# A change to a kernel

A Trainium2 kernel in raw Bass. Each change is traced through the code before it is run; then its result is given, and at the end why.

## The kernel

This version passes the check below. Parts that the changes do not touch are left out, as marked.

~~~python
from contextlib import ExitStack
import concourse.bass as bass
from concourse import mybir
P = 128
TILES = 8
SLOTS = 4
GROUP = P * TILES
WIN = 2 * P
F32 = mybir.dt.float32
BF16 = mybir.dt.bfloat16
FP8 = mybir.dt.float8e4
I32 = mybir.dt.int32
# ... lines 13 to 20 left out
CAP = 32
QB4 = P // CAP
NSRC = (18, 16, 16, 16, 16, 16)
NTILE = (18, 16, 16, 16, 16, 17)
OVR = 1
def build(nc, x, src, dst, edge_attr, edge_weight, W1, b1, W2, b2, W3, b3, L2_W, L2_b,
          L3_W, L3_b, gamma, beta, out):
    N, D = x.shape
# ... lines 29 to 32 left out
    NB = -(-N // P)
    NFULL = N // P
    NREST = N - NFULL * P
    GFULL = E // GROUP
    EREST = E - GFULL * GROUP
    TP = EREST // TILES
    NG = -(-E // GROUP)
# ... lines 40 to 44 left out
    NGRP = -(-NB // QB4)
    NSB = NB + 1
    SLOTW = NGRP * NSB
    NBATCH = len(NSRC)
    FIRST_TILE = [sum(NTILE[:b]) for b in range(NBATCH)]
    G_COLS = [n * P // 4 for n in NSRC]
    BATCH_COLS = [g + n * P // 2 for g, n in zip(G_COLS, NTILE)]
    BATCH_AT = [sum(BATCH_COLS[:b]) for b in range(NBATCH)]
    ROW_COLS = sum(BATCH_COLS)
    KEYS = 2 * NB
    ctx = ExitStack()
    with ctx:
# ... lines 57 to 67 left out
            def local(name):
                if name not in names:
                    names[name] = held.enter_context(nc.semaphore(name))
                return names[name]
# ... lines 72 to 74 left out
        wslot = sb("wslot", [P, SLOTW])
# ... lines 76 to 87 left out
        ov_rows = sb("ov_rows", [P, OVR, D])
# ... lines 89 to 99 left out
        A_END = 30144
        assert A_MSG + SLOTS * TILES * D <= A_END
        arena = sb("arena", [P, A_END])
        def part(at, n, dt=F32):
            return arena[:, at:at + n] if dt == F32 else arena[:, at:at + n].bitcast(dt)
# ... lines 105 to 116 left out
        src_lo = sb("src_lo", [P, NG + 1, TILES])
        src_hi = sb("src_hi", [P, NG + 1, TILES])
# ... lines 119 to 126 left out
        banks = pb("banks", [P, 8, 512])
# ... lines 128 to 130 left out
        table = nc.dram_tensor("node_table", (NB * P, D), F32).ap()
        table_v = table.rearrange("(p b) f -> p b f", p=P)
        in_order = nc.dram_tensor("node_rows", ((NB + 1) * P, D), F32).ap()
        gs = nc.dram_tensor("onehots", (NGRP * P, ROW_COLS), F32).ap()
# ... lines 135 to 325 left out
        CHUNKS = -(-NG * TILES // P)
# ... lines 327 to 345 left out
        held, local = stage()
# ... lines 347 to 352 left out
        with nc.Block() as block:
# ... lines 354 to 402 left out
            def _(act):
                act.wait_ge(hi_turned, 1)
                for c in range(0, CHUNKS, 4):
                    n, rows = min(4, CHUNKS - c), min(P, NG * TILES - c * P)
# ... lines 407 to 418 left out
        with nc.Block() as block:
# ... lines 420 to 432 left out
            def _(dve):
# ... lines 434 to 447 left out
                def turn(t, last):
                    for j in range(4):
                        g = t * 4 + j
                        if j < 3:
                            make(g + 1, t, j + 1)
                        elif not last:
                            make(g + 1, t + 1, 0)
                        weight(g, j)
# ... lines 456 to 522 left out
            def _(pool):
                pool.sem_inc(cell_kept, 2)
                with pool.Fori(0, NT4) as t:
                    for j in range(4):
# ... lines 527 to 529 left out
                        here = in_cell[:, bass.ds(blk, 2)]
# ... lines 531 to 624 left out
        def aggregate_block(weighted):
            TG = SLOTS
            turns = NG // TG
            idx_ready, hot_ready, gathered, summed = (slot_sems(f"agg_{n}") for n in ("idx", "onehot", "gathered", "summed"))
            step, window, taken, added, scaled, high, rest, middle, parts_ready = (
                sem(f"agg_{n}") for n in ("step", "window", "slot_taken", "added", "scaled", "high", "rest", "middle", "parts"))
            nstep = 2 if weighted else 1
            with nc.Block() as block:
                def at(t, j):
# ... lines 634 to 654 left out
                def _(pool):
# ... lines 656 to 660 left out
                    def gather(u, k):
                        pool.indirect_dma_start(
                            out=msg[:, u, k, :], out_offset=None, in_=table,
                            in_offset=bass.IndirectOffsetOnAxis(ap=idx[:, u, k:k + 1], axis=0),
                        ).then_inc(gathered[u], 16)
# ... lines 666 to 671 left out
                def _(dve):
# ... lines 673 to 688 left out
                    def add_sums(t, j):
                        l, u, n = at(t, j)
                        blk = dve.value_load(base_blk[0:1, bass.ds(l, 1)], min_val=0, max_val=NB - 1)
                        here = acc[:, bass.ds(blk * D, 2 * D)].rearrange("p (a f) -> p a f", a=2)
# ... lines 693 to 734 left out
        def count_sources():
            keys = onehot_b[:, 0, :, 0:2 * P].rearrange("p k (a e) -> p k a e", a=2)
            held, local = stage()
# ... lines 738 to 760 left out
        accD_raw = arena[:, 0:NGRP * QB4 * D]
        accD = accD_raw[:, 0:NB * D].rearrange("p (b f) -> p b f", f=D)
# ... lines 763 to 790 left out
        def place_slots():
            held, local = stage()
# ... lines 793 to 801 left out
            with nc.Block() as block:
# ... lines 803 to 819 left out
                def _(dve):
# ... lines 821 to 837 left out
                    def add_slots(g, u):
                        blk = dve.value_load(base_blk[0:1, bass.ds(g, 1)], min_val=0, max_val=NB - 1)
                        here = slots[:, bass.ds(blk * NSB, NSB)]
                        dve.wait_ge(summed, g + 3)
                        dve.wait_ge(placed, g + 3)
                        nc.vector.tensor_tensor(here, here, banks[:, u, 0:NSB], ALU.add).then_inc(placed, 1)
# ... lines 844 to 851 left out
                    def turn(g, u, more):
                        if more:
                            make_rows(g + 2, u)
                        add_slots(g, u)
                        if more:
                            make_values(g + 2, u)
                            make_tiles(g + 2, u)
# ... lines 859 to 888 left out
            with nc.Block() as block:
                def move(eng, v):
                    n = 0
                    for q in range(QB4):
                        rows = slice(q * CAP, (q + 1) * CAP)
                        for h in range(2):
                            frm = slots_v[(v * 2 + h) * CAP:(v * 2 + h + 1) * CAP, :, :, :]
                            to = plane[v * 2 + h].rearrange("p (d s) -> p d s", s=NSB)[rows, :, :]
                            if h == 0:
                                eng.dma_start(to, frm[:, :, q, :]).then_inc(moved, 16)
                            elif q:
                                eng.dma_start(to, frm[:, :, q - 1, :]).then_inc(moved, 16)
                            else:
                                eng.dma_start(to[:, 1:NGRP, :], frm[:, 0:NGRP - 1, QB4 - 1, :]).then_inc(moved, 16)
# ... lines 903 to 911 left out
                def _(dve):
                    nc.vector.memset(plane[1][0:CAP, 0:NSB], 0.0).then_inc(m_zero, 1)
                    nc.vector.memset(plane[3][0:CAP, 0:NSB], 0.0).then_inc(m_zero, 1)
# ... lines 915 to 919 left out
                    dve.wait_ge(moved, 16 * 4 * QB4)
# ... lines 921 to 967 left out
            with nc.Block() as block:
                @block.vector
                def _(dve):
                    nc.vector.memset(degrees, 0.0).then_inc(deg_zero, 1)
                    with dve.Fori(0, NGRP) as d:
                        for b in range(NBATCH):
                            at = bass.ds(d * NSB + FIRST_TILE[b], NTILE[b])
# ... lines 975 to 977 left out
                            by_tile_inner(src_tiles(b), lo_b[:, at]).then_inc(src_hot, 1)
                            if b != ACT_B:
                                dve.wait_ge(sent[b], d * 16 + 16)
                                by_tile_outer(s_part(b), dst_b[:, at]).then_inc(s_hot, 1)
# ... lines 982 to 984 left out
                def _(pe):
# ... lines 986 to 988 left out
                    with pe.Fori(0, NGRP) as d:
                        for b in range(NBATCH):
                            pe.wait_ge(src_hot, d * NBATCH + (b + 1))
                            pe.wait_ge(g_kept, d * NBATCH + (b + 1))
                            for i in range(NSRC[b]):
                                s = FIRST_TILE[b] + i
                                nc.tensor.matmul(degrees[:, s:s + 1], src_tiles(b)[:, :, i], ones_b[:, 0:1], start=False, stop=True,
                                                 skip_group_check=True)
                            if NTILE[b] > NSRC[b]:
                                nc.tensor.matmul(degrees, src_tiles(b)[:, :, NSRC[b]], hi_hot, start=False, stop=True, skip_group_check=True)
                            for i in range(NSRC[b]):
# ... lines 1000 to 1002 left out
                def _(act):
                    act.sem_inc(s_hot_a, 1)
                    with act.Fori(0, NGRP) as d:
                        act.wait_ge(s_hot_a, d + 1)
                        act.sem_inc(sent_seen, 1)
                        nc.scalar.activation(neg_key, dst_key[:, bass.ds(d * NSB + FIRST_TILE[ACT_B], NTILE[ACT_B])], ACT.Copy, scale=-1.0).then_inc(negated, 1)
                        act.wait_ge(negated, d + 1)
                        act.sem_inc(sent_seen, 1)
                        for b in range(NBATCH):
                            for i in range(b * 3, min(b * 3 + 3, NTILE[ACT_B])):
# ... lines 1013 to 1017 left out
                            g_part = packed[:, BATCH_AT[b]:BATCH_AT[b] + G_COLS[b]].bitcast(FP8)
                            for i in range(0, NSRC[b], 8):
                                n = min(8, NSRC[b] - i)
                                m = nc.scalar.copy(g_part[:, i * P:(i + n) * P], turned[b % 2][:, i * P:(i + n) * P], saturate=True)
                            m.then_inc(g_kept, 1)
                        act.wait_ge(s_far, d * NBATCH + NBATCH)
                        act.sem_inc(sent_seen, 1)
                        nc.scalar.activation(s_part(ACT_B), far, ACT.Relu, bias=1.0, scale=-1.0).then_inc(s_hot_a, 1)
                @block.sync
                def _(sp):
                    for b in range(NBATCH):
                        sp.sem_inc(sent[b], 16)
                    with sp.Fori(0, NGRP) as d:
                        for b in range(NBATCH):
                            sp.wait_ge(g_kept, d * NBATCH + (b + 3))
                            sp.sem_inc(both_seen, 1)
                            if b == ACT_B:
                                sp.wait_ge(s_hot_a, d + 2)
                            else:
                                sp.wait_ge(s_hot, d * (NBATCH - 1) + (b + 1))
                            sp.sem_inc(both_seen, 1)
                            sp.dma_start(gs[bass.ds(d * P, P), BATCH_AT[b]:BATCH_AT[b] + BATCH_COLS[b]],
                                         packed[:, BATCH_AT[b]:BATCH_AT[b] + BATCH_COLS[b]]).then_inc(sent[b], 16)
                    for b in range(NBATCH):
                        sp.wait_ge(sent[b], 16 * NGRP + 16)
# ... lines 1043 to 1065 stand in the diff
            rest_low, rest_top = (x_rest.bitcast(BF16).rearrange("p (n two) -> p n two", two=2)[:, :, i] for i in range(2))
            acc_top = accD_raw.bitcast(BF16).rearrange("p (n two) -> p n two", two=2)[:, :, 1]
# ... lines 1068 to 1145 stand in the diff
                        here = accD_raw[:, bass.ds(d * (QB4 * D), QB4 * D)].rearrange("p (q f) -> p q f", q=QB4)
                        start = frm[:, bass.ds(d * (QB4 * D), QB4 * D)].rearrange("p (q f) -> p q f", q=QB4)
                        sums = group_sums[:, :].rearrange("p (q f) -> p q f", q=QB4)[:, :, SUM_PARTS[c]]
                        if c == 0:
                            pool.wait_ge(evac, g + 2)
# ... lines 1151 to 1166 stand in the diff
                        nc.gpsimd.tensor_copy(idx_now[:, 0:1], idx_ov[:, bass.ds(d, 1)]).then_inc(ov_picked, 1)
                    def gather_overflow(g, h):
                        if h:
                            pool.wait_ge(x_stored, 32 * h)
                            pool.sem_inc(ov_seen, 1)
                        pool.wait_ge(ov_done, g + OVR)
                        pool.sem_inc(ov_seen, 1)
                        pool.wait_ge(ov_picked, g + 1)
                        pool.sem_inc(ov_seen, 1)
                        pool.indirect_dma_start(
                            out=ov_rows[:, 0, :], out_offset=None, in_=table,
                            in_offset=bass.IndirectOffsetOnAxis(ap=idx_now[:, 0:1], axis=0),
                        ).then_inc(ov_in, 16)
# ... lines 1180 to 1205 stand in the diff
                    nc.gpsimd.tensor_copy(idx_now[:, 0:1], idx_ov[:, 0:1]).then_inc(ov_picked, 1)
                    for h in range(hops):
                        turn(h * NGRP, 0, h)
                        with pool.Fori(1, NGRP) as d:
                            turn(d + h * NGRP, d, h)
                @block.vector
                def _(dve):
                    def split_x(b):
# ... lines 1214 to 1309 stand in the diff
                spmm(x_raw, accD_raw, 1)
            with nc.Else():
                aggregate_all(False)
        start_hop()
        with nc.If(fast_ok == 1):
            place_slots()
            with nc.Block() as block:
                @block.vector
                def _(dve):
                    nc.vector.memset(accD_raw[:, NB * D:NGRP * QB4 * D], 0.0)
            spmm(xc_raw, f01_raw, HOPS)
            with nc.Block() as block:
                @block.vector
                def _(dve):
                    nc.vector.tensor_copy(fcur, accD)
        with nc.Else():
            with nc.Fori(0, HOPS):
                aggregate_all(True)
                end_hop()
            count_sources()
        x_again, x_in_again = sem("x_again"), sem("x_in_again")
        with nc.Block() as block:
            @block.vector
            def _(dve):
# ... lines 1334 to 1336 left out
                nc.vector.memset(wslot[:, :], 1.0)
# ... lines 1338 to 1344 left out
        def layernorm(x, y, to):
            step, sq, rt = sem("ln_step"), sem("ln_squared"), sem("ln_root")
            with nc.Block() as block:
                @block.vector
                def _(dve):
# ... lines 1350 to 1355 left out
                    link(nc.vector.tensor_tensor(to, x, y, ALU.add))
                    link(nc.vector.tensor_reduce(s1[:, :], to, AX, ALU.add))
# ... lines 1358 to 1366 left out
                def _(act):
                    act.wait_ge(step, 4)
                    nc.scalar.activation(tmp[:, :, :], to, ACT.Square).then_inc(sq, 1)
# ... lines 1370 to 1373 left out
        def store_both(frm):
            s, r = sem("table_stored_again"), sem("rows_stored")
            with nc.Block() as block:
                @block.sync
                def _(sp):
                    sp.dma_start(table_v, frm).then_inc(s, 16)
# ... lines 1380 to 1385 left out
        def store_table(frm):
            s = sem("table_stored_again")
            with nc.Block() as block:
                @block.sync
                def _(sp):
                    sp.dma_start(table_v, frm).then_inc(s, 16)
# ... lines 1392 to 1395 left out
        HD = D + 1
# ... lines 1397 to 1399 left out
        AT = SLOTS * TILES * KS
        HT = AT + SLOTS * TILES * DE
        rows = f01_raw[:, 0:AT].rearrange("p (u k f) -> p u k f", u=SLOTS, k=TILES)
# ... lines 1403 to 1409 left out
        hot = l1_part(SLOTS * TILES * P // 2, BF16).rearrange("p (u k n) -> p u k n", u=SLOTS, k=TILES)
# ... lines 1411 to 1415 left out
        rest = l1_part(2 * TILES * D).rearrange("p (q k f) -> p q k f", q=2, k=TILES)
# ... lines 1417 to 1434 left out
        gathered, attr_in, dst_in, xwin_in, idx_ready = (slot_sems(f"l1_{n}") for n in ("gathered", "attr", "dst", "xwin", "idx"))
# ... lines 1436 to 1449 left out
        def half_steps(eng, step, looped, last):
            def turn(q0, g0, t0):
                for i in range(QT):
                    step(i, lambda lag: (q0(i - lag), g0((i - lag) // 2), t0((i - lag) // QT)))
# ... lines 1454 to 1466 left out
        with nc.Fori(0, sweeps1):
            with nc.Block() as block:
                @block.sync
                def _(sp):
# ... lines 1471 to 1474 left out
                    def load_xwin(g, u, free):
                        at = sp.value_load(first_at[0:1, bass.ds(g, 1)], min_val=0, max_val=NB * P - 1)
                        when(sp, transposed, free)
                        sp.dma_start(xwin[:, u, :], in_order[bass.ds(at, P), :]).then_inc(xwin_in[u], 16)
# ... lines 1479 to 1493 left out
                    for u in range(SLOTS):
                        g = (NT - 1) * SLOTS + u
                        at, p = (g, P) if g < GFULL else (g, TP) if g == GFULL and TP else (0, P if GFULL else TP)
# ... lines 1497 to 1500 left out
                def _(pool):
                    with pool.Fori(0, NT) as t:
                        for u in range(SLOTS):
# ... lines 1504 to 1506 left out
                            for k in range(TILES):
# ... lines 1508 to 1510 left out
                                ).then_inc(gathered[u], 16)
                @block.scalar
                def _(act):
                    def set_indices(g, u):
                        nc.scalar.copy(idx[:, u, :], src_i[:, bass.ds(g, 1), :].rearrange("p a k -> p (a k)")).then_inc(idx_ready[u], 1)
                    for u in range(SLOTS):
                        set_indices(u, u)
                    def step(i, at):
                        q3, g3, q2, g2, q1, (q, g, t) = at(L_MAP)[0], at(L_MAP)[1], at(L_LIN2)[0], at(L_LIN2)[1], at(L_LIN1)[0], at(0)
                        now, w, r = i % 2, (i - L_MAP) // 2 % NPARTS, (i - L_MAP) // 2 % 2
                        if live(q3) and now:
                            when(act, mapped, g3 + 1)
                            when(act, summed, g3 - (NPARTS - 1))
                            nc.scalar.copy(parts[:, w, :, 0:D], psM).then_inc(hi_ready, 1)
# ... lines 1525 to 1528 left out
                        if live(q3) and now:
                            when(act, rest_ready, g3 + 1)
                            nc.scalar.copy(parts[:, w, :, HD:HD + D], rest[:, r, :, :]).then_inc(mid_ready, 1)
# ... lines 1532 to 1535 left out
                        if live(q):
                            when(act, transposed, q + (FREE + 1))
                            when(act, lin1, q - 1)
                            nc.scalar.copy(rowsT[:, now, :], psT2[now]).then_inc(rowsT_ready, 1)
# ... lines 1540 to 1543 left out
                def _(dve):
# ... lines 1545 to 1588 left out
                    def step(i, at):
# ... lines 1590 to 1605 left out
                        if live(done[0]) and now:
# ... lines 1607 to 1611 left out
                            here = acc[:, bass.ds(blk * HD, 2 * HD)].rearrange("p (a f) -> p a f", a=2)
# ... lines 1613 to 1726 left out
        def between_sums():
            held, local = stage()
# ... lines 1729 to 1744 left out
            with nc.Block() as block:
                @block.vector
                def _(dve):
                    n = [0]
                    def done(ins):
# ... lines 1750 to 1836 left out
                def _(pe):
                    def turn(i):
                        which, c = JOBS[i]
                        at = (tmp, xc)[which]
                        pe.wait_ge(given, i + 1)
                        if i >= 2:
                            pe.wait_ge(kept, i - 1)
                        for k in range(PAIRS):
                            b = c * CB + 2 * k
                            m = nc.tensor.transpose(banks[0:2 * D, 2 * (i % 2) + k // 4, k % 4 * P:(k % 4 + 1) * P],
                                                    at[:, b:b + 2, :].rearrange("p b f -> p (b f)"), ident[:, :])
                        m.then_inc(turned, 1)
# ... lines 1849 to 1907 left out
        store = sem("out_stored")
# ... lines 1909 to 1917 left out
def kernel(**inputs):
# ... lines 1919 to 1924 left out
    for name in _INS:
        a = np.ascontiguousarray(inputs[name])
        arrays[f"in_{name}"] = a
        args.append(nc.dram_tensor(f"in_{name}", a.shape, mb.dt.from_np(a.dtype), kind="ExternalInput").ap())
# ... lines 1929 to 1931 left out
~~~

## The check

Each version is built for the chip and then run in the instruction-level simulator with its race detector on. The run must end, and the outputs must be finite and agree with the reference within bounds. A version can fail by a data race, a semaphore race, a deadlock, NaN or inf, wrong values, a read of memory that it has not written, or a refusal by the build. The simulator fills memory that was never written with NaN and refuses most reads of bytes that still belong to an earlier tile. The race detector takes semaphore waits and drains, with what follows from them, as order. Queue order serves between TensorE's matmuls and transposes, except in the row-tile case below; on another engine it does not order a compute instruction's write after an earlier compute instruction's read, whatever the distance. It also counts as data races, when nothing orders them, two engines on one PSUM bank and 32-partition quadrant, reads included; two matmuls from different row tiles of one tiling mode into one bank and quadrant; and two Pool instructions in which different Q7 cores both read or both write the same 16 partitions, the cores being counted from each operand's start partition. A wait on an engine's compute instruction covers its earlier compute instructions. Most reads of SBUF or PSUM bytes last written under another tensor's name are refused, padding included.

## Change 1, to the kernel above

~~~diff
--- before.py
+++ after.py
@@ -1043,23 +1043,38 @@
             clear([negated, s_far, s_hot_a, deg_zero, sent_seen, both_seen, src_hot, turned_done, g_kept, s_hot, *sent])
             held.close()
         group_sums = sb("group_sums", [P, QB4 * 3 * D])
-        MT = max(NTILE)
         PW = 3 * D // 2
         x_rest = part(4800, 4800)
         next_rest = part(9600, 4800)
         MP_AT, RING_AT = 14400, 19776
-        mp = part(MP_AT, 3 * MT * PW).rearrange("p (r t w) -> p r t w", r=3, t=MT)
-        mp_b = part(MP_AT, 3 * MT * PW, BF16).rearrange("p (r t w) -> p r t w", r=3, t=MT)
-        mp_rest = mp[:, :, :, D // 2:PW]
-        mp_high = mp_b[:, :, :, 0:D]
-        mp_low, mp_mid = (mp_b[:, :, :, D + i:3 * D:2] for i in range(2))
-        ring = [part(RING_AT + b * max(BATCH_COLS), BATCH_COLS[b]) for b in range(NBATCH)]
-        assert MP_AT + 3 * MT * PW <= RING_AT and RING_AT + NBATCH * max(BATCH_COLS) <= A_END
+        FIRST, SECOND = range(NBATCH // 2), range(NBATCH // 2, NBATCH)
+        assert NBATCH % 2 == 0 and NTILE[2] * PW <= (NG + 1) * TILES and NTILE[3] * PW <= (NG + 1) * TILES
+        mp_words, mp_at = [], MP_AT
+        for b in range(NBATCH):
+            words = NTILE[b] * PW
+            if b in (2, 3):
+                mp_words.append((src_lo, src_hi)[b - 2].rearrange("p g k -> p (g k)")[:, 0:words])
+            else:
+                mp_words.append(part(mp_at, words))
+                mp_at += words
+        assert mp_at <= RING_AT
+        mp = [w.rearrange("p (t w) -> p t w", w=PW) for w in mp_words]
+        mp_b = [w.bitcast(BF16).rearrange("p (t w) -> p t w", w=2 * PW) for w in mp_words]
+        mp_rest = [m[:, :, D // 2:PW] for m in mp]
+        mp_high = [m[:, :, 0:D] for m in mp_b]
+        mp_low, mp_mid = ([m[:, :, D + i:3 * D:2] for m in mp_b] for i in range(2))
+        S_COLS = [n * P // 2 for n in NTILE]
+        G_AT = [RING_AT + sum(G_COLS[:b]) for b in range(NBATCH)]
+        S_AT = [RING_AT + sum(G_COLS) + sum(S_COLS[:b]) for b in range(NBATCH)]
+        g_ring = [part(G_AT[b], G_COLS[b], FP8) for b in range(NBATCH)]
+        s_ring = [part(S_AT[b], S_COLS[b], BF16) for b in range(NBATCH)]
+        assert RING_AT + ROW_COLS <= A_END
         SUM_PARTS = (slice(0, D), slice(D, 3 * D, 2), slice(D + 1, 3 * D, 2))
-        X_AHEAD = 2
+        X_AHEAD = NBATCH // 2
         LATE = NBATCH - 1
         EARLY_GROUPS = -(-FIRST_TILE[LATE] // QB4)
-        assert EARLY_GROUPS < NGRP - 3
+        LAST_TILE = (NGRP - 1) * QB4
+        assert EARLY_GROUPS < NGRP - 3 and LAST_TILE > FIRST_TILE[LATE]
         def spmm(x_raw, frm, hops):
             held, local = stage()
             x_top = x_raw.bitcast(BF16).rearrange("p (n two) -> p n two", two=2)[:, :, 1]
@@ -1068,78 +1083,103 @@
             next_low, next_top = (next_rest.bitcast(BF16).rearrange("p (n two) -> p n two", two=2)[:, :, i] for i in range(2))
             x_resting, x_ready, x_stored, x_moved, rest_moved, next_resting, next_split = (
                 local(f"mul_{n}") for n in ("x_rest", "x_ready", "x_stored", "x_moved", "rest_moved", "next_rest", "next_split"))
-            last_added, added_up, add_seen, top_seen, top_done, slot_seen, ov_seen, g_seen, ov_picked, g_done, s_done, m_done, r_done, lo_done, evac, ov_done, move_seen, split_seen = (
-                local(f"mul_{n}") for n in ("last_added", "added_up", "add_seen", "top_seen", "top_done", "slot_seen", "overflow_seen", "gather_seen", "overflow_picked", "gathered", "scattered", "weighted", "rest", "low", "evacuated", "overflow", "move_seen", "split_seen"))
-            ring_in = [local(f"mul_ring_in{b}") for b in range(NBATCH)]
+            last_added, added_up, add_seen, top_seen, top_done, slot_seen, ov_seen, g_seen, ov_picked, g_done, s_done, m_done, evac, ov_done, move_seen = (
+                local(f"mul_{n}") for n in ("last_added", "added_up", "add_seen", "top_seen", "top_done", "slot_seen", "overflow_seen", "gather_seen", "overflow_picked", "gathered", "scattered", "weighted", "evacuated", "overflow", "move_seen"))
+            g_in, s_in, r_done, lo_done = ([local(f"mul_{n}{b}") for b in range(NBATCH)] for n in ("gather_in", "scatter_in", "rest", "low"))
             ov_in = local("mul_ov_in")
             def batch(b):
                 return slice(FIRST_TILE[b] * D, (FIRST_TILE[b] + NSRC[b]) * D)
-            def bank_tiles(b, h):
-                n = NTILE[b] - NSRC[b] if h == 1 else 0
+            before_last = slice(FIRST_TILE[LATE] * D, LAST_TILE * D)
+            last_rows = slice(LAST_TILE * D, NB * D)
+            MOVES = NBATCH + 1
+            def half_tiles(b, i):
+                n = NTILE[b] - NSRC[b] if i == 1 else 0
                 per = NSRC[b] // 2
-                return slice(h * per, h * per + per + n), banks[:, 2 * (b % 2) + h, 0:(per + n) * D].rearrange("p (t f) -> p t f", f=D)
+                return slice(i * per, i * per + per + n), banks[:, 2 * (b % 2) + i, 0:(per + n) * D].rearrange("p (t f) -> p t f", f=D)
             with nc.Block() as block:
                 @block.sync
                 def _(sp):
-                    def fetch(g, d, b):
+                    def fetch_gather(g, d, b):
                         if not isinstance(g, int) or g > 0:
-                            sp.wait_ge(s_done, g * NBATCH + (b - NBATCH + 1 + 3))
+                            sp.wait_ge(g_done, g * (2 * NBATCH) + (2 * b + 2 - 2 * NBATCH))
                             sp.sem_inc(slot_seen, 1)
-                        sp.dma_start(ring[b], gs[bass.ds(d * P, P), BATCH_AT[b]:BATCH_AT[b] + BATCH_COLS[b]]).then_inc(ring_in[b], 16)
-                    def store(h, first, last, groups):
+                        sp.dma_start(g_ring[b].bitcast(F32), gs[bass.ds(d * P, P), BATCH_AT[b]:BATCH_AT[b] + G_COLS[b]]).then_inc(g_in[b], 16)
+                    def fetch_scatter(g, d, b):
+                        if not isinstance(g, int) or g > 0:
+                            sp.wait_ge(s_done, g * NBATCH + (b + 1 - NBATCH))
+                            sp.sem_inc(slot_seen, 1)
+                        sp.dma_start(s_ring[b].bitcast(F32), gs[bass.ds(d * P, P), BATCH_AT[b] + G_COLS[b]:BATCH_AT[b] + BATCH_COLS[b]]).then_inc(s_in[b], 16)
+                    def turn(g, d, before):
+                        for b in FIRST:
+                            fetch_gather(g, d, b)
+                        if before is not None:
+                            for b in SECOND:
+                                fetch_scatter(g - 1, before, b)
+                        for b in SECOND:
+                            fetch_gather(g, d, b)
+                        for b in FIRST:
+                            fetch_scatter(g, d, b)
+                    def store_early(h):
                         sp.wait_ge(ov_in, 16 * h * NGRP)
                         sp.sem_inc(slot_seen, 1)
-                        sp.wait_ge(added_up, 3 * ((h - 1) * NGRP + groups + 1))
+                        sp.wait_ge(added_up, 3 * h * NGRP)
                         sp.sem_inc(slot_seen, 1)
-                        sp.dma_start(table_v[:, first:last, :], accD[:, first:last, :]).then_inc(x_stored, 16)
+                        sp.dma_start(table_v[:, 0:LAST_TILE, :], accD[:, 0:LAST_TILE, :]).then_inc(x_stored, 16)
                     for h in range(hops):
-                        for b in range(NBATCH):
-                            fetch(h * NGRP, 0, b)
-                            if h and b == 1:
-                                store(h, 0, FIRST_TILE[LATE], EARLY_GROUPS)
-                        for b in range(NBATCH):
-                            fetch(h * NGRP + 1, 1, b)
+                        turn(h * NGRP, 0, NGRP - 1 if h else None)
+                        if h:
+                            store_early(h)
+                        turn(h * NGRP + 1, 1, 0)
                         with sp.Fori(2, NGRP) as d:
-                            for b in range(NBATCH):
-                                fetch(d + h * NGRP, d, b)
+                            turn(d + h * NGRP, d, d - 1)
+                    for b in SECOND:
+                        fetch_scatter(hops * NGRP - 1, NGRP - 1, b)
                 @block.scalar
                 def _(act):
                     def copy_sums(g):
-                        act.wait_ge(s_done, g * NBATCH + 3)
-                        act.wait_ge(added_up, g * 3)
+                        act.wait_ge(s_done, g * NBATCH + NBATCH)
+                        act.sem_inc(top_seen, 1)
+                        act.wait_ge(added_up, g * 3 + 3)
                         act.sem_inc(top_seen, 1)
                         nc.scalar.copy(group_sums[:, :].rearrange("p (q f) -> p q f", q=QB4), banks[:, 4:8, 0:3 * D]).then_inc(evac, 1)
-                    def move(h, b, groups):
-                        act.wait_ge(added_up, 3 * (h * NGRP + groups + 1))
+                    def move(cols, groups):
+                        act.wait_ge(added_up, 3 * (groups + 1))
                         act.sem_inc(move_seen, 1)
-                        nc.scalar.copy(x_raw[:, batch(b)], accD_raw[:, batch(b)]).then_inc(x_moved, 1)
-                    def turn(g, h, leaves, enters):
+                        nc.scalar.copy(x_raw[:, cols], accD_raw[:, cols]).then_inc(x_moved, 1)
+                    def turn(g, h, leaves, enters, ends=False):
                         for b in range(NBATCH):
-                            n = g * NBATCH + b
-                            if enters and b == 3:
-                                move(h - 1, LATE, NGRP)
-                                act.wait_ge(ov_in, 16 * h * NGRP)
-                                act.sem_inc(move_seen, 1)
-                                act.dma_start(table_v[:, FIRST_TILE[LATE]:NB, :], accD[:, FIRST_TILE[LATE]:NB, :]).then_inc(x_stored, 16)
-                            act.wait_ge(s_done, n + 1)
-                            act.sem_inc(top_seen, 1)
+                            if not isinstance(g, int) or g > 0:
+                                act.wait_ge(s_done, g * NBATCH + (b + 1 - NBATCH))
+                                act.sem_inc(top_seen, 1)
+                            if not ends or b + 2 < NBATCH:
+                                act.wait_ge(g_in[(b + 2) % NBATCH], g * 16 + (16 if b + 2 < NBATCH else 32))
+                                act.sem_inc(top_seen, 1)
                             for i in range(2):
-                                tiles, bank = bank_tiles(b, i)
+                                tiles, bank = half_tiles(b, i)
                                 if NTILE[b] > NSRC[b] and i == 1:
                                     act.wait_ge(ov_done, g + (1 + OVR))
                                     act.sem_inc(top_seen, 1)
-                                act.wait_ge(m_done, n * 2 + (i + 1))
-                                nc.scalar.copy(mp_high[:, b % 3, tiles, :], bank).then_inc(top_done, 1)
-                                if b == 1 and i == 0 and (not isinstance(g, int) or g > 0):
-                                    copy_sums(g)
+                                act.wait_ge(m_done, g * (2 * NBATCH) + (2 * b + i + 1))
+                                nc.scalar.copy(mp_high[b][:, tiles, :], bank).then_inc(top_done, 1)
                             if leaves and b != LATE:
-                                move(h, b, EARLY_GROUPS)
+                                move(batch(b), h * NGRP + EARLY_GROUPS)
+                            if enters and b == 0:
+                                move(before_last, g - 1)
+                            if b == FIRST[-1]:
+                                if enters:
+                                    act.wait_ge(ov_in, 16 * h * NGRP)
+                                    act.sem_inc(move_seen, 1)
+                                    act.wait_ge(added_up, 3 * g + 3)
+                                    act.sem_inc(move_seen, 1)
+                                    act.dma_start(table_v[:, LAST_TILE:NB, :], accD[:, LAST_TILE:NB, :]).then_inc(x_stored, 16)
+                                elif not isinstance(g, int) or g > 0:
+                                    copy_sums(g - 1)
                     act.sem_inc(evac, 1)
                     for h in range(hops):
                         turn(h * NGRP, h, False, h > 0)
                         with act.Fori(1, NGRP - 1) as d:
                             turn(d + h * NGRP, h, False, False)
-                        turn(h * NGRP + NGRP - 1, h, h + 1 < hops, False)
+                        turn(h * NGRP + NGRP - 1, h, h + 1 < hops, False, h + 1 == hops)
                 @block.gpsimd
                 def _(pool):
                     def add_up(g, d, c):
@@ -1151,16 +1191,6 @@
                         pool.wait_ge(added_up, g * 3 + (c + 3))
                         pool.sem_inc(add_seen, 1)
                         nc.gpsimd.tensor_tensor(here, here if c else start, sums, ALU.add).then_inc(added_up, 1)
-                    def split_rest(g, d):
-                        cols = bass.ds(d * (QB4 * D), QB4 * D)
-                        pool.wait_ge(added_up, g * 3 + 6)
-                        pool.sem_inc(split_seen, 1)
-                        nc.gpsimd.tensor_tensor(next_rest[:, cols], accD_raw[:, cols], acc_top[:, cols], ALU.subtract).then_inc(next_resting, 1)
-                    def split_low(g, d):
-                        cols = bass.ds(d * (QB4 * D), QB4 * D)
-                        pool.wait_ge(next_resting, g + 1)
-                        pool.sem_inc(split_seen, 1)
-                        nc.gpsimd.tensor_tensor(next_low[:, cols], next_rest[:, cols], next_top[:, cols], ALU.subtract).then_inc(next_split, 1)
                     def pick_overflow(g, d):
                         pool.wait_ge(ov_in, g * 16)
                         pool.sem_inc(ov_seen, 1)
@@ -1180,26 +1210,17 @@
                     def turn(g, d, h):
                         opens = isinstance(d, int) and d == 0
                         for b in range(NBATCH):
-                            pool.wait_ge(r_done, (g * NBATCH + b) * 2 + 6)
-                            nc.gpsimd.tensor_tensor(mp_low[:, b % 3, 0:NTILE[b], :], mp_rest[:, b % 3, 0:NTILE[b], :],
-                                                    mp_mid[:, b % 3, 0:NTILE[b], :], ALU.subtract).then_inc(lo_done, 1)
-                            if opens and h and b == 1:
+                            pool.wait_ge(r_done[b], g * 2 + 4)
+                            nc.gpsimd.tensor_tensor(mp_low[b], mp_rest[b], mp_mid[b], ALU.subtract).then_inc(lo_done[b], 1)
+                            if b == (2 if opens and h else 0):
+                                gather_overflow(g, h if opens else 0)
+                            if not opens and b == FIRST[-1]:
+                                if h:
+                                    pool.wait_ge(x_moved, MOVES * h)
+                                    pool.sem_inc(add_seen, 1)
                                 for c in range(3):
-                                    add_up(g - 1, NGRP - 1, c)
-                            if b == (3 if opens else 0):
-                                gather_overflow(g, h if opens else 0)
-                            if not opens and b == 1 and h:
-                                pool.wait_ge(x_moved, NBATCH * h)
-                                pool.sem_inc(add_seen, 1)
-                                pool.wait_ge(rest_moved, NBATCH * h)
-                                pool.sem_inc(add_seen, 1)
-                            if not opens and 1 <= b <= 3:
-                                add_up(g - 1, d - 1, b - 1)
-                            if not opens and h + 1 < hops and b == 4:
-                                split_rest(g - 1, d - 1)
-                            if not opens and h + 1 < hops and b == 5:
-                                split_low(g - 1, d - 1)
-                            if b == 5:
+                                    add_up(g - 1, d - 1, c)
+                            if b == LATE:
                                 pick_overflow(g + 1, d + 1)
                     pool.sem_inc(added_up, 3)
                     pool.sem_inc(ov_done, OVR)
@@ -1214,96 +1235,125 @@
                         nc.vector.tensor_tensor(x_rest[:, batch(b)], x_raw[:, batch(b)], x_top[:, batch(b)], ALU.subtract).then_inc(x_resting, 1)
                         dve.wait_ge(x_resting, b + 1)
                         nc.vector.tensor_tensor(rest_low[:, batch(b)], x_rest[:, batch(b)], rest_top[:, batch(b)], ALU.subtract).then_inc(x_ready, 1)
-                    def split_next(g, d):
+                    def split_next(g, d, h):
                         cols = bass.ds(d * (QB4 * D), QB4 * D)
+                        n = g - h
+                        if h:
+                            dve.wait_ge(rest_moved, MOVES * h)
+                            dve.sem_inc(move_seen, 1)
                         dve.wait_ge(added_up, g * 3 + 6)
                         nc.vector.tensor_tensor(next_rest[:, cols], accD_raw[:, cols], acc_top[:, cols], ALU.subtract).then_inc(next_resting, 1)
-                        dve.wait_ge(next_resting, g + 1)
+                        dve.wait_ge(next_resting, n + 1)
                         nc.vector.tensor_tensor(next_low[:, cols], next_rest[:, cols], next_top[:, cols], ALU.subtract).then_inc(next_split, 1)
-                    def move(h, b, groups):
-                        dve.wait_ge(next_split, h * NGRP + groups)
-                        nc.vector.tensor_copy(x_rest[:, batch(b)], next_rest[:, batch(b)]).then_inc(rest_moved, 1)
+                    def move(cols, h, groups):
+                        dve.wait_ge(next_split, h * (NGRP - 1) + groups)
+                        nc.vector.tensor_copy(x_rest[:, cols], next_rest[:, cols]).then_inc(rest_moved, 1)
+                    def add_last(g, done, n):
+                        last = slice((NGRP - 1) * QB4 * D, NGRP * QB4 * D)
+                        here, start = (v[:, last].rearrange("p (q f) -> p q f", q=QB4) for v in (accD_raw, frm))
+                        dve.wait_ge(s_done, g * NBATCH + NBATCH)
+                        for c in range(3):
+                            nc.vector.tensor_tensor(here, here if c else start, banks[:, 4:8, SUM_PARTS[c]], ALU.add).then_inc(done, 1)
+                            dve.wait_ge(done, n + c + 1)
+                    def enter(g, h):
+                        dve.wait_ge(added_up, 3 * g)
+                        add_last(g - 1, added_up, 3 * g)
+                        dve.sem_inc(evac, 1)
+                        nc.vector.tensor_tensor(x_rest[:, last_rows], accD_raw[:, last_rows], acc_top[:, last_rows], ALU.subtract).then_inc(rest_moved, 1)
+                        nc.vector.tensor_copy(x_raw[:, last_rows], accD_raw[:, last_rows]).then_inc(x_moved, 1)
+                        dve.wait_ge(rest_moved, MOVES * h)
+                        nc.vector.tensor_tensor(rest_low[:, last_rows], x_rest[:, last_rows], rest_top[:, last_rows], ALU.subtract).then_inc(next_resting, 1)
                     def turn(g, d, h, leaves, enters):
                         for b in range(NBATCH):
-                            n = g * NBATCH + b
-                            r, half, e = b % 3, NSRC[b] // 2, NTILE[b]
-                            at = d * NSB + FIRST_TILE[b]
-                            if enters and b == 3:
-                                split_next(g - 1, NGRP - 1)
-                                move(h - 1, LATE, NGRP)
-                            dve.wait_ge(g_done, n + 1)
-                            if leaves and b != LATE:
-                                move(h, b, EARLY_GROUPS)
+                            half, at = NSRC[b] // 2, d * NSB + FIRST_TILE[b]
+                            if enters and b == SECOND[0]:
+                                enter(g, h)
                             if h == 0 and isinstance(d, int) and d == 0 and X_AHEAD + b < NBATCH:
                                 split_x(X_AHEAD + b)
-                            if e > NSRC[b]:
-                                dve.wait_ge(ov_in, g * 16 + 16)
-                                nc.vector.tensor_scalar(banks[:, 2 * (b % 2) + 1, half * D:(half + 1) * D], ov_rows[:, 0, :],
-                                                        wslot[:, bass.ds(at + NSRC[b], 1)], None, ALU.mult).then_inc(ov_done, 1)
                             for i in range(2):
+                                dve.wait_ge(g_done, g * (2 * NBATCH) + (2 * b + i + 1))
+                                if NTILE[b] > NSRC[b] and i == 1:
+                                    dve.sem_inc(move_seen, 1)
+                                    dve.wait_ge(ov_in, g * 16 + 16)
+                                    nc.vector.tensor_scalar(banks[:, 2 * (b % 2) + 1, half * D:(half + 1) * D], ov_rows[:, 0, :],
+                                                            wslot[:, bass.ds(at + NSRC[b], 1)], None, ALU.mult).then_inc(ov_done, 1)
                                 bank = banks[:, 2 * (b % 2) + i, 0:half * D].rearrange("p (t f) -> p t f", f=D)
                                 w = wslot[:, bass.ds(at + i * half, half)].unsqueeze(2).broadcast_to([P, half, D])
                                 nc.vector.tensor_tensor(bank, bank, w, ALU.mult).then_inc(m_done, 1)
                             for i in range(2):
-                                tiles, bank = bank_tiles(b, i)
-                                dve.wait_ge(top_done, n * 2 + (i + 1))
-                                nc.vector.tensor_tensor(mp_rest[:, r, tiles, :], bank, mp_high[:, r, tiles, :], ALU.subtract).then_inc(r_done, 1)
+                                tiles, bank = half_tiles(b, i)
+                                dve.wait_ge(top_done, g * (2 * NBATCH) + (2 * b + i + 1))
+                                nc.vector.tensor_tensor(mp_rest[b][:, tiles, :], bank, mp_high[b][:, tiles, :], ALU.subtract).then_inc(r_done[b], 1)
+                            if leaves and b != LATE:
+                                move(batch(b), h, EARLY_GROUPS)
+                            if enters and b == 0:
+                                move(before_last, h - 1, NGRP - 1)
+                        if (not isinstance(d, int) or d > 0) and h + 1 < hops:
+                            split_next(g - 1, d - 1, h)
                     for b in range(X_AHEAD):
                         split_x(b)
-                    dve.sem_inc(r_done, 4)
+                    for s in r_done:
+                        dve.sem_inc(s, 2)
                     for h in range(hops):
                         turn(h * NGRP, 0, h, False, h > 0)
                         with dve.Fori(1, NGRP - 1) as d:
                             turn(d + h * NGRP, d, h, False, False)
                         turn(h * NGRP + NGRP - 1, NGRP - 1, h, h + 1 < hops, False)
-                    dve.wait_ge(s_done, hops * NGRP * NBATCH + 3)
-                    last = slice((NGRP - 1) * QB4 * D, NGRP * QB4 * D)
-                    here, start = (v[:, last].rearrange("p (q f) -> p q f", q=QB4) for v in (accD_raw, frm))
-                    for c in range(3):
-                        nc.vector.tensor_tensor(here, here if c else start, banks[:, 4:8, SUM_PARTS[c]], ALU.add).then_inc(last_added, 1)
-                        dve.wait_ge(last_added, c + 1)
+                    add_last(hops * NGRP - 1, last_added, 0)
                 @block.tensor
                 def _(pe):
                     def gather(g, b):
-                        pe.wait_ge(ring_in[b], g * 16 + 16)
-                        pe.wait_ge(r_done, (g * NBATCH + (b + 1)) * 2)
-                        pe.sem_inc(g_seen, 1)
-                        hot = ring[b][:, 0:G_COLS[b]].bitcast(FP8)
                         half = NSRC[b] // 2
+                        freed, turns = (b - 2) % NBATCH, 0 if b >= 2 else -1
                         for i in range(NSRC[b]):
                             s = FIRST_TILE[b] + i
                             cols = slice(s * D, (s + 1) * D)
                             to = banks[:, 2 * (b % 2) + i // half, i % half * D:(i % half + 1) * D]
+                            if i % half == 0:
+                                pe.wait_ge(r_done[freed], (g + turns) * 2 + (2 + i // half + 1))
+                                pe.sem_inc(g_seen, 1)
                             for c, x_part in enumerate((x_top[:, cols], rest_top[:, cols], rest_low[:, cols])):
-                                m = nc.tensor.matmul(to, hot[:, i * P:(i + 1) * P], x_part, start=c == 0, stop=c == 2)
-                        m.then_inc(g_done, 1)
+                                m = nc.tensor.matmul(to, g_ring[b][:, i * P:(i + 1) * P], x_part, start=c == 0, stop=c == 2)
+                            if i % half == half - 1:
+                                m.then_inc(g_done, 1)
                     def scatter(g, b):
-                        n = g * NBATCH + b
-                        pe.wait_ge(lo_done, n + 1)
+                        pe.wait_ge(s_in[b], g * 16 + 16)
+                        pe.sem_inc(g_seen, 1)
                         if b == 0:
                             pe.wait_ge(evac, g + 1)
-                        hot = ring[b][:, G_COLS[b]:BATCH_COLS[b]].bitcast(BF16)
+                            pe.sem_inc(g_seen, 1)
+                        pe.wait_ge(lo_done[b], g + 1)
                         for i in range(NTILE[b]):
                             for q in range(QB4):
                                 rows = slice(q * CAP, (q + 1) * CAP)
-                                m = nc.tensor.matmul(banks[:, 4 + q, 0:3 * D], hot[rows, i * P:(i + 1) * P], mp_b[rows, b % 3, i, :],
+                                m = nc.tensor.matmul(banks[:, 4 + q, 0:3 * D], s_ring[b][rows, i * P:(i + 1) * P], mp_b[b][rows, i, :],
                                                      start=b == 0 and i == 0, stop=b == NBATCH - 1 and i == NTILE[b] - 1)
                         m.then_inc(s_done, 1)
                     groups = hops * NGRP
-                    pe.sem_inc(s_done, 3)
-                    pe.wait_ge(x_ready, X_AHEAD)
-                    gather(0, 0)
-                    gather(0, 1)
+                    for b in FIRST:
+                        pe.wait_ge(x_ready, b + 1)
+                        pe.sem_inc(g_seen, 1)
+                        if b < 2:
+                            pe.wait_ge(g_in[b], 16)
+                            pe.sem_inc(g_seen, 1)
+                        gather(0, b)
+                    for b in SECOND:
+                        gather(0, b)
+                    for b in FIRST:
+                        scatter(0, b)
                     with pe.Fori(0, groups - 1) as g:
-                        for b in range(NBATCH):
-                            gather(g + (b + 2) // NBATCH, (b + 2) % NBATCH)
+                        for b in FIRST:
+                            gather(g + 1, b)
+                        for b in SECOND:
                             scatter(g, b)
-                    for b in range(NBATCH):
-                        if b + 2 < NBATCH:
-                            gather(groups - 1, b + 2)
+                        for b in SECOND:
+                            gather(g + 1, b)
+                        for b in FIRST:
+                            scatter(g + 1, b)
+                    for b in SECOND:
                         scatter(groups - 1, b)
             clear([x_resting, x_ready, x_stored, x_moved, rest_moved, next_resting, next_split, last_added, added_up, add_seen, top_seen, top_done, slot_seen,
-                   ov_seen, g_seen, ov_picked, g_done, s_done, m_done, r_done, lo_done, evac, ov_done, split_seen, move_seen, *ring_in], [ov_in])
+                   ov_seen, g_seen, ov_picked, g_done, s_done, m_done, evac, ov_done, move_seen, *r_done, *lo_done, *g_in, *s_in], [ov_in])
             held.close()
         def aggregate_counted(x_raw):
             with nc.If(fast_ok == 1):
~~~

### Trace

**Step 1. Hunks in order.**
- Hunk 1: `mp` becomes six per-batch buffers, two of them in `src_lo` and `src_hi`. The ring splits into `g_ring` and `s_ring`. `X_AHEAD` goes from 2 to 3, and `LAST_TILE` is new.
- Hunk 2: semaphores `g_in`, `s_in`, `r_done` and `lo_done` become per-batch. `MOVES = 7`. SP fetches gather and scatter parts apart and stores early rows. ACT gets new waits, `copy_sums`, `move`, and the last-rows DMA.
- Hunks 3 and 4: Pool loses `split_rest` and `split_low`, and all three `add_up` calls move to b = 2.
- Hunk 5: DVE takes `split_next` (every group but the last), `add_last` and `enter`. PE is reordered into halves FIRST and SECOND.

**Step 2. Shapes.** `x_rest` has 4800 words. `NTILE` sums to 99 tiles and `QB4` is 4, which fits NB = 98, NGRP = 25, D = 48, PW = 72. Arena mp words: (18+16+16+17)*72 = 4824, and 14400+4824 = 19224, below 19776. Ring: 98*32 + 99*64 = 9472, ending at 29248, below 30144. `src_lo` must hold 1152 words, which an assert guards; E is not printed. Whether later code reads `src_lo` again is in left-out lines. A half bank is at most 9*48 = 432 fp32, within 512.

**Step 3. Does PE reuse a gather bank too early?** `gather(g,b)` waits `r_done[freed] >= (g+turns)*2 + (2 + i//half + 1)`. With the initial 2, gather(0,0) needs 1. gather(7,3) needs `r_done[1] >= 17`, which is half 0 of batch 1 in group 7. That DVE subtract waited `top_done`, so ACT has read the bank as well. DVE, ACT and PE take turns on each bank.

**Step 4. Does PE read `g_ring` before its DMA lands?** PE waits `g_in` only for b < 2 at the start. ACT waits `g_in[(b + 2) % NBATCH]` before the top copies of b; DVE's `r_done[b]` follows those, and gather b+2 waits on it. For b = 4 the value is g*16+32, the next group's fetch of batch 0. The refill waits `g_done >= g*12 + 2b + 2 - 12`, the previous use. One DMA per semaphore is in flight. `s_in` is waited by PE directly, and its refill waits `s_done`. Both hold.

**Step 5. Are the mp buffers free?** PE scatters in batch order 0..5 per group, so `s_done` is g*6+b+1 after (g,b). ACT waits g*6+b+1-6, the same batch one group earlier. DVE and Pool follow through `top_done` and `r_done[b] >= g*2+4`. Closed by `act.wait_ge(s_done, g * NBATCH + (b + 1 - NBATCH))`.

**Step 6. Can the new order deadlock?** In a middle trip PE runs gather(g+1,0..2), scatter(g,3..5), gather(g+1,3..5), scatter(g+1,0..2). gather(g+1,1) needs `r_done[5]` of g, hence `ov_in`, which Pool issues after batch 0 of g. SP's turn(g+1) fetches scatter(g,3..5) after gathers whose waits name earlier PE work. `copy_sums(g-1)` at b = 2 of turn g needs scatter(g-1,5), which comes after gather(g,2), and that needs only `r_done[0]` of g. At a hop entry ACT's DMA waits added_up 3g+3, which DVE gives at b = 3, after ACT's copies for b = 2. Pool waits x_stored 32h at b = 2, and SP's store needs added_up 3g, reached in the previous turn. No cycle appears.

**Step 7. Sums at the hop entry.** Pool's add of group k leaves added_up at 3k+6. `enter(g,h)` waits 3g (group g-2), adds three times and reaches 3g+3. Then `dve.sem_inc(evac, 1)` makes evac g+1, what scatter(g,0) waits for. The DVE increments come after Pool's, since 3g needs Pool's add, and before Pool's next, which needs 3g+3. The additions read one PSUM operand each and wait `done` between them. No race there.

**Step 8. Are x parts moved before the next hop's gathers?** gather(25,0) waits `r_done[4]` of group 24, after the moves of batches 0..3 on both ACT and DVE. gather(25,5) waits `r_done[3]` of 25, after `before_last` (b = 0) and `enter` (b = 3). `x_moved` is 5+1+1 = 7, equal to `MOVES`, and so is `rest_moved`. The early move waits added_up 3*(h*25+22), which is group 20 added, covering tiles 0..83; batches 0..4 end at 81. Pool's dropped `rest_moved` wait is replaced: DVE's `x_moved` comes after its reads of accD. Fine.

**Step 9. Does `split_next` still order its two instructions?** The first writes `next_rest[:, cols]` with `.then_inc(next_resting, 1)`; the second reads those bytes after `dve.wait_ge(next_resting, n + 1)`, with `n = g - h`. The argument is g = h*25+d-1, so the wait value is 24h+d.
- Hop 0: d = 1 waits 1 and d = 24 waits 24; the counts after the writes are 1 and 24. Exact.
- `enter(25,1)` ends with `rest_low[:, last_rows] ... .then_inc(next_resting, 1)`, so the count becomes 25.
- Hop 1, d = 1: the wait is for 25, but the count is already 25 before the write, which would make it 26. The wait passes at once.
- Hop 1, d = 12: the wait is 36; the count before the write is 36.
- Hop 1, d = 24: the wait is 48; before the write the count is 48.

So in every split of hop 1 the reader follows the writer with nothing ordering them. Neither `added_up` nor `rest_moved` waits for the new write, as both stand before it. The Trainium skill's VectorE page says the drain between two DVE instructions does not make a same-engine read-after-write safe, so queue order does not close this.

**Step 10. Is that split reached?** It runs for `h + 1 < hops`, so h = 1 needs at least three hops. `HOPS` is in left-out lines. The printed `if h:` wait on `rest_moved` inside `split_next` has a use only with three or more hops, and the fallback loops `nc.Fori(0, HOPS)`. With two hops the bad wait is never emitted. Three or more is the likelier reading.

**Step 11. Remaining places.** `move` uses `next_split >= h*24 + groups`, which matches, since `enter` does not increment `next_split`. The overflow multiply waits both `g_done` halves and `ov_in`. Scatter row tiles write separate banks 4..7. Table stores wait `ov_in`, and Pool waits both stores through 32*h. The `clear` list names the new semaphores.

**Step 12. Weighing.** Everything else traced closes. The one fault is `next_resting`: the count includes `enter`'s increment, while `n = g - h` takes it away. From hop 1 the read of `next_rest` in the second subtraction is unordered with its write, on any schedule, if HOPS is at least 3. The values may still come out right in the simulator, but its race detector should report the pair first. The forecast is a data race on SBUF; the doubt is HOPS and the unseen uses of `src_lo`.

Verdict before the run: it fails with a data race (chance of passing: 30 in 100).

### Result

The version failed with a data race.

~~~text
RaceCondition: Single-core race (core 0)
READ(arena) without proper synchronization with prior op WRITE(arena) which is DVE instruction #2610, but this READ is only synchronized with DVE instructions through #2607.
Prior Instruction I-8591 : DVE TensorTensor out=[dt.float32@arena_set:R[DVE_tmp_8612][[30144, 128], [1, 192]]] in=[dt.float32@arena_set:R[DVE_tmp_8598][[30144, 128], [1, 192]], dt.bfloat16@arena_set:R[DVE_tmp_8606][[60288, 128], [2, 192]]] op=AluOpType.subtract  update:S[mul_next_rest]++1
Current Instruction I-8615 : DVE TensorTensor out=[dt.bfloat16@arena_set:R[DVE_tmp_8626][[60288, 128], [2, 192]]] in=[dt.float32@arena_set:R[DVE_tmp_8612][[30144, 128], [1, 192]], dt.bfloat16@arena_set:R[DVE_tmp_8620][[60288, 128], [2, 192]]] op=AluOpType.subtract  update:S[mul_next_split]++1
~~~

## Trying a fix

Step 9 found it: I-8591 (DVE #2610) is the write of `next_rest[:, cols]`, I-8615 the subtraction into `next_low` that reads it, synchronized only through #2607. `n + 1` lacks the `h` increments of `next_resting` that `enter` makes; the wait must name `g + 1`.

~~~diff
--- before.py
+++ after.py
@@ -1238,5 +1238,4 @@
                     def split_next(g, d, h):
                         cols = bass.ds(d * (QB4 * D), QB4 * D)
-                        n = g - h
                         if h:
                             dve.wait_ge(rest_moved, MOVES * h)
@@ -1244,5 +1243,5 @@
                         dve.wait_ge(added_up, g * 3 + 6)
                         nc.vector.tensor_tensor(next_rest[:, cols], accD_raw[:, cols], acc_top[:, cols], ALU.subtract).then_inc(next_resting, 1)
-                        dve.wait_ge(next_resting, n + 1)
+                        dve.wait_ge(next_resting, g + 1)
                         nc.vector.tensor_tensor(next_low[:, cols], next_rest[:, cols], next_top[:, cols], ALU.subtract).then_inc(next_split, 1)
                     def move(cols, h, groups):
~~~

Each hop makes 24 splits, and each later hop one `enter`, so the count before a split is exactly `g` and after it `g + 1`. The wait is reachable and covers the write in every hop. `next_split` has no extra increment, so its waits stay. No space or new semaphore is needed. The remaining risk is a fault later in the hops, or in unseen reads of `src_lo` and `src_hi`, hidden by the first stop. Chance of passing: 84 in 100.

The patched version passed the check.

The patched version passed, so waiting `g + 1` closes the pair, and no later fault or `src_lo` fault shows in the simulator; it was not run on a chip. This cures the fault and gives up no part of the change. One phrase of the forecast is false: "Each hop makes 24 splits". Under `h + 1 < hops` the last hop makes none, which leaves the counts before every emitted split intact. No other printed wait needs mending.

## Why change 1 failed

The deciding rule is the check's: on the Vector engine a read after a write takes its order from a drain or from a semaphore wait that cannot pass before the write, or a later compute instruction of the same engine, has completed; queue order does not give it. Before the change, in every hop but the last, each of the 25 groups, the last group included, incremented `next_resting` once, and both engines waited `g + 1`.

A chip could be harmed too: the Trainium skill's VectorE page measures stale reads between consecutive DVE instructions with no semaphore, despite the drain, though for a per-partition scalar and for the tail of a tile, not for a whole tile read from its start as here.

The trace in hindsight. Step 9 decided it, and its counts hold when recounted, the d = 12 and d = 24 cases included.

Step 10 left `HOPS` open, in left-out lines. Under `h + 1 < hops` an h = 1 split needs three hops, and in hop 0 the wait is exact, so the failure settles that there are at least three. Step 2's doubt about later uses of `src_lo` is answered for the simulator by the patched version, which passed with those buffers in place. Step 12's remark that values may come out right was not tested. The trace named no second fault, and none appeared.

To carry over. When a counted semaphore is incremented at more than one place, recount the wait value over the second outer pass; a correction that subtracts the pass number is right only if each pass really makes one increment fewer.
